# A change to a kernel

A Trainium2 kernel in raw Bass. Each change is traced through the code before it is run; then its result is given, and at the end why.

## The inputs

From the reference program:

~~~python
kernel_name = 'mk_vit_tower_d1_tok_img768_r4_277655'
~~~

The reference program's inputs, by name, type and shape:

~~~text
x: float32 [64, 3, 96, 96]
L0_tok_W: float32 [192, 768]
L0_tok_b: float32 [192]
L0_attn_Wq: float32 [192, 192]
L0_attn_bq: float32 [192]
L0_attn_Wk: float32 [192, 192]
L0_attn_bk: float32 [192]
L0_attn_Wv: float32 [192, 192]
L0_attn_bv: float32 [192]
L0_attn_Wo: float32 [192, 192]
L0_attn_g: float32 [16]
L0_ffn_Wg: float32 [8, 192]
L0_ffn_bg: float32 [8]
L0_ffn_Wqkv: float32 [576, 192]
L0_ffn_bqkv: float32 [576]
L0_ffn_Wproj: float32 [192, 192]
L0_ffn_bproj: float32 [192]
L0_ffn_A: float32 [8, 16, 192]
L0_ffn_ba: float32 [8, 16]
L0_ffn_Bm: float32 [8, 576, 16]
L0_ffn_bb: float32 [8, 576]
~~~

## The kernel

This version passes the check below. Parts that the changes do not touch are left out, as marked.

~~~python
import concourse.bass as bass
from concourse import mybir
from contextlib import ExitStack
# ... lines 4 to 9 stand in the diff
    TILES, P, CK, T = x_tiles.shape
    D = w_tok.shape[2]
    H = 12
# ... lines 13 to 35 stand in the diff
            return ctx.enter_context(nc.semaphore(name))
        tok_w = sb("tok_w", [P, CK, D])
# ... lines 38 to 45 stand in the diff
        qkv2_w1 = sb("qkv2_w1", [D2 + 1 + E, 3 * D])
        lora_w = sb("lora_w", [R, 3 * D])
        proj_w0 = sb("proj_w0", [P, D])
        proj_w1 = sb("proj_w1", [D2, D])
        proj_b = sb("proj_b", [T, D])
        ident = sb("ident", [P, P])
        keep = sb("keep", [T, T])
        g_sb = sb("g_sb", [T, 2 * DH])
        rope_sb = sb("rope_sb", [T, 2 * DH])
        rope = sb("rope", [T, 2 * DH])
        minus_half = sb("minus_half", [T, 2 * H])
        x_sb = [sb(f"x_sb{i}", [P, CK, T]) for i in range(2)]
# ... lines 58 to 67 stand in the diff
        rstd0 = sb("rstd0", [T, 1])
        xn = sb("xn", [T, 2 * P])
        xnT = sb("xnT", [P, 2, T])
        sq = sb("sq", [T, 2 * H, DH])
        ss = sb("ss", [T, 2 * H])
        ms = sb("ms", [T, 2 * H])
        rms = sb("rms", [T, 2 * H])
# ... lines 75 to 85 stand in the diff
        rstd1 = sb("rstd1", [T, 1])
        xc = sb("xc", [T, 2 * P])
        x2T = sb("x2T", [P, 2, T])
# ... lines 89 to 93 left out
        top = sb("top", [T, E])
        top2 = sb("top2", [T, E])
        rest = sb("rest", [T, 2 * E])
# ... lines 97 to 107 stand in the diff
        banks = [bank(f"bank{i}") for i in range(8)]
        ps_tok = banks[0][0:T, 0:D]
        ps_xnT = banks[0][:, D:D + 2 * T]
        ps_qk1 = banks[2][0:T, 0:2 * D]
        ps_gate = banks[2][0:T, 0:R + E]
        ps_qk2 = banks[2][0:T, 0:2 * D]
# ... lines 114 to 129 stand in the diff
        slots_in = sem("slots_in")
        zeros_set = sem("zeros_set")
        fills_set = sem("fills_set")
# ... lines 133 to 147 left out
        v1_copied = sem("v1_copied")
        sq_set = sem("sq_set")
        ss_set = sem("ss_set")
        ms_set = sem("ms_set")
        rms_set = sem("rms_set")
# ... lines 153 to 166 stand in the diff
        h1_set = sem("h1_set")
        h1b_set = sem("h1b_set")
        stat1_set = sem("stat1_set")
# ... lines 170 to 184 left out
        combine_set = sem("combine_set")
        hw_set = sem("hw_set")
        catT_done = sem("catT_done")
# ... lines 188 to 211 stand in the diff
                self.eng, self.n, self.parity = eng, n, parity
                self.fixed = isinstance(n, int)
            def works(self, stage):
                return not self.fixed or 0 <= self.n - stage < TILES
            def par(self, stage):
                return (self.parity + stage) % 2
            def began(self, stage, back=0):
                return not self.fixed or self.n - stage - back >= 0
            def upto(self, stage, back=0):
                count = self.n - stage + (1 - back)
                return min(count, TILES) if self.fixed else count
# ... lines 223 to 234 left out
        block = ctx.enter_context(nc.Block())
        @block.sync
        def _(sp):
            sp.dma_start(tok_w[:, :, :], w_tok).then_inc(weights_in, 16)
            for dst, src in ((tok_b, b_tok.broadcast_to([T, D])), (ident, identity)):
                sp.dma_start(dst[:, :], src).then_inc(consts_in, 16)
            sp.dma_start(x_sb[0][:, :, :], x_tiles[0]).then_inc(x_in[0], 16)
# ... lines 242 to 253 stand in the diff
                sp.wait_ge(tok_done, 2 * m + (k - 1))
                sp.dma_start(x_sb[k][:, :, :], x_pairs[m, k]).then_inc(x_in[k], 16)
            def store(m, k):
                sp.wait_ge(out_set, 2 * m + (k + 1))
                sp.dma_start(out_pairs[m, k], out_sb[k][:, :]).then_inc(out_stored, 16)
            load(1, 0)
            load(1, 1)
            with sp.Fori(FIRST // 2, TILES // 2) as m:
# ... lines 262 to 266 left out
            sp.wait_ge(out_stored, 16 * TILES)
        @block.tensor
        def _(pe):
            def transpose(dst, src):
                n = src.shape[0]
                return nc.tensor.transpose(dst, src, ident[0:n, 0:n])
            def tokens(s):
                pe.wait_ge(x_in[s.parity], s.patches())
                if s.began(0, 1):
                    pe.wait_ge(xnT_copied, s.upto(0, 1))
                for c in range(CK):
                    mm = nc.tensor.matmul(ps_tok, x_sb[s.par(0)][:, c, :], tok_w[:, c, :],
                                          start=(c == 0), stop=(c == CK - 1))
                mm.then_inc(tok_done, 1)
            def turn_xn(s):
                pe.wait_ge(xn_set, s.upto(0))
                for c in range(2):
                    mm = transpose(ps_xnT[:, c * T:(c + 1) * T], xn[:, c * P:(c + 1) * P])
                mm.then_inc(xnT_done, 1)
            def project1(s):
                pe.wait_ge(xnT_copied, s.upto(0))
                if s.began(2, 1):
                    pe.wait_ge(slot2_set, s.upto(2, 1))
                if s.began(2):
                    pe.wait_ge(hw_set, s.upto(2))
                for sem_, dst, c0, c1 in ((qk1_done, ps_qk1, 0, 2 * D), (v1_done, ps_v1, 2 * D, 3 * D)):
                    nc.tensor.matmul(dst, xnT[:, 0, :], qkv1_w0[:, c0:c1], start=True, stop=False)
                    nc.tensor.matmul(dst, xnT[0:D2 + 1, 1, :], qkv1_w1[:, c0:c1],
                                     start=False, stop=True).then_inc(sem_, 1)
            def turn_slot1(s, i):
                if i == 0:
# ... lines 298 to 339 stand in the diff
                    pe.wait_ge(catT_copied, s.upto(2, 1))
                pe.wait_ge(v1_copied, s.upto(1))
                for c in range(2):
                    mm = transpose(ps_x2T[:, c * T:(c + 1) * T], xc[:, c * P:(c + 1) * P])
                mm.then_inc(x2T_done, 1)
            def gate(s):
                pe.wait_ge(x2T_copied, s.upto(2))
                if s.began(2, 1):
                    pe.wait_ge(slot2_set, s.upto(2, 1))
                pe.wait_ge(qk1_copied, s.upto(1))
                nc.tensor.matmul(ps_gate, x2T[:, 0, :], gate_w0[:, :], start=True, stop=False)
                nc.tensor.matmul(ps_gate, x2T[0:D2 + 1, 1, :], gate_w1[:, :],
                                 start=False, stop=True).then_inc(gate_done, 1)
            def turn_cat(s):
                pe.wait_ge(combine_set, s.upto(2))
                pe.wait_ge(hw_set, s.upto(2))
                pe.wait_ge(v1_copied, s.upto(0))
                transpose(ps_x2T[:, 0:T], xc[:, P:2 * P])
                transpose(ps_x2T[:, T:2 * T], hw[:, :, :].rearrange("t e r -> t (e r)"))\
                    .then_inc(catT_done, 1)
            def project2(s):
                pe.wait_ge(catT_copied, s.upto(2))
                pe.wait_ge(qk1_copied, s.upto(0))
                if s.began(3):
                    pe.wait_ge(pT_copied[2], s.upto(3))
                for sem_, dst, c0, c1 in ((qk2_done, ps_qk2, 0, 2 * D), (v2_done, ps_v2, 2 * D, 3 * D)):
                    nc.tensor.matmul(dst, x2T[:, 0, :], qkv2_w0[:, c0:c1], start=True, stop=False)
                    nc.tensor.matmul(dst, catT[0:D2 + 1 + E, 0, :], qkv2_w1[:, c0:c1],
                                     start=False, stop=False)
                    nc.tensor.matmul(dst, catT[:, 1, :], lora_w[:, c0:c1],
                                     start=False, stop=True).then_inc(sem_, 1)
            def turn_slot2(s, i):
                if i == 0:
# ... lines 373 to 394 stand in the diff
                if i == 0:
                    pe.wait_ge(v2_copied, s.upto(3))
                elif i == 1:
                    pe.wait_ge(shift_set[3], s.upto(3))
                else:
                    pe.wait_ge(pT_copied[i - 2], s.upto(3))
                for g in range(HR):
                    mm = transpose(ps_pT[i][:, g * T:(g + 1) * T], prob[:, i * HR + g, :])
                mm.then_inc(pT_done[i], 1)
            def values2(s):
                pe.wait_ge(pT_copied[3], s.upto(3))
# ... lines 406 to 415 stand in the diff
                transpose(ps_z2T[:, 0:T], z[:, 0:P])
# ... lines 417 to 423 stand in the diff
            def step(s):
# ... lines 425 to 437 stand in the diff
                if s3: turn_prob(s, 0)
                if s0: project1(s)
                if s1: scores1(s, 3)
                if s3: turn_prob(s, 1)
                if s2: turn_cat(s)
                if s3: turn_prob(s, 2)
# ... lines 444 to 453 stand in the diff
        @block.scalar
        def _(act):
            copy = nc.scalar.copy
            def copy_xnT(s):
                act.wait_ge(xnT_done, s.upto(0))
                copy(xnT[:, :, :], ps_xnT.rearrange("p (c t) -> p c t", c=2)).then_inc(xnT_copied, 1)
            def copy_qk1(s):
                act.wait_ge(qk1_done, s.upto(0))
                if s.began(0, 2):
                    act.wait_ge(qkn_set, s.upto(0, 2))
# ... lines 464 to 490 stand in the diff
                    act.wait_ge(qk2_done, s.upto(2, 1))
                if s.began(2, 1):
                    act.wait_ge(v2_done, s.upto(2, 1))
                copy(x2T[:, :, :], ps_x2T.rearrange("p (c t) -> p c t", c=2)).then_inc(x2T_copied, 1)
            def router_exp(s):
                act.wait_ge(nmax_set, s.upto(2))
                if s.began(2, 1):
# ... lines 498 to 500 left out
            def copy_catT(s):
                act.wait_ge(catT_done, s.upto(2))
                copy(catT[:, :, :], ps_x2T.rearrange("p (c t) -> p c t", c=2)).then_inc(catT_copied, 1)
# ... lines 504 to 520 stand in the diff
                nc.scalar.activation(heads, heads, ACT.Exp, scale=SM_SCALE).then_inc(prob_set[g], 1)
            def copy_probT(s, g):
# ... lines 523 to 531 stand in the diff
                copy(z2T[0:D2, 1, :], ps_z2T[0:D2, T:2 * T]).then_inc(z2T_copied, 1)
# ... lines 533 to 539 stand in the diff
                if s1: squares(s, 0)
                if s3: probs(s, 2)
                if s2: router_exp(s)
                if s1: squares(s, 1)
                if s0: copy_xnT(s)
                if s3: probs(s, 3)
                if s1: squares(s, 2)
                if s3: copy_probT(s, 0)
                if s0: copy_qk1(s)
# ... lines 549 to 563 stand in the diff
        def _(dve):
            def embed(s):
                dve.wait_ge(tok_done, s.upto(0))
                if s.began(0, 2):
                    dve.wait_ge(h1_set, s.upto(0, 2))
                if s.began(0, 1):
                    dve.wait_ge(xn_set, s.upto(0, 1))
                nc.vector.tensor_tensor(h0[s.par(0)][:, :], ps_tok, tok_b[:, :], ALU.add).then_inc(h0_set, 1)
            def stats(s, stage, src, src_sem, stat, stat_sem):
                dve.wait_ge(src_sem, s.upto(stage))
                nc.vector.bn_stats(stat[:, :], src[:, :]).then_inc(stat_sem, 1)
            def moments(mv, stat, mv_sem):
                nc.vector.bn_aggr(mv[:, :], stat[:, :]).then_inc(mv_sem, 1)
            def variance(s, stage, mv, mv_sem, var, var_sem):
                dve.wait_ge(mv_sem, s.upto(stage))
                nc.vector.tensor_scalar(var[:, :], mv[:, 1:2], LN_EPS, None, ALU.add).then_inc(var_sem, 1)
            def normalize0(s):
                dve.wait_ge(rstd0_set, s.upto(0))
                if s.began(0, 1):
                    dve.wait_ge(xnT_done, s.upto(0, 1))
                nc.vector.tensor_scalar(xn[:, 0:D], h0[s.par(0)][:, :], mv0[:, 0:1], rstd0[:, 0:1],
                                        ALU.subtract, ALU.mult).then_inc(xn_set, 1)
            def normalize1(s):
                dve.wait_ge(rstd1_set, s.upto(1))
                if s.began(1, 1):
                    dve.wait_ge(catT_done, s.upto(1, 1))
                nc.vector.tensor_scalar(xc[:, 0:D], h1[s.par(1)][:, :], mv1[:, 0:1], rstd1[:, 0:1],
                                        ALU.subtract, ALU.mult).then_inc(xc_set, 1)
            def head_sums(s):
                dve.wait_ge(sq_set, s.upto(0))
                nc.vector.tensor_reduce(ss[:, :], sq[:, :, :], AX.X, ALU.add).then_inc(ss_set, 1)
                dve.wait_ge(ss_set, s.upto(0))
                nc.vector.tensor_scalar(ms[:, :], ss[:, :], 1.0 / DH, RMS_EPS, ALU.mult, ALU.add)\
                    .then_inc(ms_set, 1)
            def head_norm(s):
                dve.wait_ge(rms_set, s.upto(1))
                if s.began(1, 1):
                    dve.wait_ge(own_set, s.upto(1, 1))
                nc.vector.tensor_tensor(qkn[:, :, :], qk1[s.par(1)][:, :, :],
                                        rms[:, :].unsqueeze(2).broadcast_to([T, 2 * H, DH]),
                                        ALU.mult).then_inc(qkn_set, 1)
# ... lines 605 to 611 stand in the diff
                    table = rope[:, DH + i * HALF:DH + (i + 1) * HALF].unsqueeze(1)
                    op = nc.vector.tensor_tensor(other[:, :, dst], qkn[:, :, src],
                                                 table.broadcast_to([T, 2 * H, HALF]), ALU.mult)
                op.then_inc(other_set, 1)
# ... lines 616 to 624 stand in the diff
                    dve.wait_ge(xc_set, s.upto(1, 2))
                if s.began(1, 2):
                    dve.wait_ge(h1b_set, s.upto(1, 2))
                nc.vector.tensor_tensor(h1[s.par(1)][:, :], ps_y1, h0[s.par(1)][:, :], ALU.add)\
# ... lines 629 to 633 left out
            def route(s):
# ... lines 635 to 645 left out
                nc.vector.tensor_tensor(picked[:, :], ex[:, 0:E], rest[:, 0:E], ALU.subtract)\
# ... lines 647 to 657 left out
            def shift(s, g):
                dve.wait_ge(s2_done[g], s.upto(3))
                heads = slice(g * HR, (g + 1) * HR)
                scores = ps_s2[g].rearrange("t (h k) -> t h k", h=HR)
                nc.vector.tensor_reduce(smax[:, heads], scores, AX.X, ALU.max).then_inc(smax_set[g], 1)
                dve.wait_ge(smax_set[g], s.upto(3))
                if s.began(3, 1):
                    dve.wait_ge(pT_done[g], s.upto(3, 1))
                nc.vector.tensor_tensor(prob[:, heads, :], scores,
                                        smax[:, heads].unsqueeze(2).broadcast_to([T, HR, T]),
                                        ALU.subtract).then_inc(shift_set[g], 1)
            def copy_probT(s, g):
                dve.wait_ge(pT_done[g], s.upto(3))
                nc.vector.tensor_copy(probT[:, g * HR:(g + 1) * HR, :],
# ... lines 672 to 679 stand in the diff
                                        rden[:, :].unsqueeze(2).broadcast_to([T, H, DH]),
                                        ALU.mult).then_inc(z2_set, 1)
            def residual2(s):
                dve.wait_ge(y2_done, s.upto(3))
                dve.wait_ge(h1b_set, s.upto(3))
                if s.began(3, 1):
                    dve.wait_ge(out_stored, s.upto(3, 1) * 16)
                nc.vector.tensor_tensor(out_sb[s.par(3)][:, :], ps_y2, h1b[s.par(3)][:, :], ALU.add)\
                    .then_inc(out_set, 1)
            def step(s):
                s0, s1, s2, s3 = (s.works(k) for k in range(STAGES))
                if s0:
# ... lines 692 to 703 stand in the diff
                if s3: shift(s, 3)
                if s2: route(s)
                if s3: copy_probT(s, 1)
                if s0: head_sums(s)
                if s3: copy_probT(s, 3)
                if s1:
                    residual1(s)
                    stats(s, 1, h1[s.par(1)], h1_set, stat1, stat1_set)
                    dve.wait_ge(stat1_set, s.upto(1))
                if s3: divide(s)
                if s1:
# ... lines 715 to 722 stand in the diff
            nc.vector.memset(top2[:, :], -1.0)
            for i in range(2):
                nc.vector.memset(v2[i][:, :, DH:DH + 1], 1.0)
# ... lines 726 to 728 left out
            dve.wait_ge(weights_in, 16 * WEIGHTS)
            run(dve, step)
        @block.gpsimd
        def _(pool):
            def rstd0_(s):
                pool.wait_ge(var0_set, s.upto(0))
                if s.began(0, 1):
# ... lines 736 to 738 left out
            def rstd1_(s):
                pool.wait_ge(var1_set, s.upto(1))
                if s.began(1, 1):
# ... lines 742 to 744 left out
            def square_qk(s):
                pool.wait_ge(qk1_copied, s.upto(0))
                if s.began(0, 1):
                    pool.wait_ge(ss_set, s.upto(0, 1))
                q = qk1[s.par(0)][:, :, :]
                nc.gpsimd.tensor_tensor(sq[:, :, :], q, q, ALU.mult).then_inc(sq_set, 1)
            def rms_(s):
                pool.wait_ge(ms_set, s.upto(0))
                if s.began(0, 1):
                    pool.wait_ge(qkn_set, s.upto(0, 1))
                nc.gpsimd.tensor_tensor(rms[:, :], ms[:, :], minus_half[:, :], ALU.pow)\
                    .then_inc(rms_set, 1)
# ... lines 757 to 763 stand in the diff
            def mask(s, g):
                pool.wait_ge(square_set[g], s.upto(1))
                heads = pat[:, g * HR:(g + 1) * HR, :]
                nc.gpsimd.tensor_tensor(heads, heads, keep[:, :].unsqueeze(1).broadcast_to([T, HR, T]),
                                        ALU.mult).then_inc(pat_set[g], 1)
            def add_bias(s):
                pool.wait_ge(h1_set, s.upto(1))
                if s.began(1, 2):
                    pool.wait_ge(out_set, s.upto(1, 2))
                nc.gpsimd.tensor_tensor(h1b[s.par(1)][:, :], h1[s.par(1)][:, :], proj_b[:, :], ALU.add)\
                    .then_inc(h1b_set, 1)
            def step(s):
                s0, s1, _, _ = (s.works(k) for k in range(STAGES))
                if s0: rstd0_(s)
                if s1: own_half(s); mask(s, 0); mask(s, 1); mask(s, 2)
                if s0: square_qk(s)
# ... lines 780 to 790 stand in the diff
def kernel(**inputs):
    import numpy as np
    import concourse.bacc as bacc
    from concourse.bass_utils import run_bass_kernel_spmd
    IMG, C, SIDE, PATCH, PER_TILE = 64, 3, 96, 16, 3
    H, DH, D, BASE = 12, 16, 192, 512.0
    N = SIDE // PATCH
    S = N * N
    TILES = -(-IMG // PER_TILE)
    T = PER_TILE * S
    x = np.asarray(inputs["x"])
    starts = [min(PER_TILE * t, IMG - PER_TILE) for t in range(TILES)]
    xt = x.reshape(IMG, C, N, PATCH, N, PATCH).transpose(1, 3, 5, 0, 2, 4).reshape(-1, 128, IMG, S)
    x_tiles = np.stack([xt[:, :, a:a + PER_TILE] for a in starts])
# ... lines 805 to 811 stand in the diff
    def strips_qkv(a):
        return np.concatenate([strips(a[:D]), strips(a[D:2 * D]), a[2 * D:]], 0)
    g["L0_ffn_Wqkv"] = strips_qkv(g["L0_ffn_Wqkv"])
    g["L0_ffn_bqkv"] = strips_qkv(g["L0_ffn_bqkv"])
    g["L0_ffn_bb"] = np.stack([strips_qkv(a) for a in g["L0_ffn_bb"]])
    g["L0_ffn_Bm"] = np.stack([strips_qkv(a) for a in g["L0_ffn_Bm"]])
    row = lambda n: g[n].reshape(1, -1)
    w_tok = g["L0_tok_W"].T.reshape(-1, 128, D).transpose(1, 0, 2)
    w_qkv1 = np.concatenate([np.concatenate([g["L0_attn_W" + c].T for c in "qkv"], 1),
                             np.concatenate([row("L0_attn_b" + c) for c in "qkv"], 1)], 0)
    a = g["L0_ffn_A"].reshape(-1, D)
    w_gate = np.concatenate([np.concatenate([a.T, g["L0_ffn_Wg"].T], 1),
# ... lines 824 to 829 stand in the diff
    at = np.arange(T)
    freqs = np.outer((at % S).astype(np.float32), inv).astype(np.float32)
    cos, sin = np.cos(freqs), np.sin(freqs)
    rope_rows = np.concatenate([cos, cos, sin, -sin], 1).astype(np.float32)
# ... lines 834 to 846 stand in the diff
    arrays = {n: np.ascontiguousarray(v) for n, v in arrays.items()}
    args = {n: nc.dram_tensor("in_" + n, v.shape, mybir.dt.from_np(v.dtype), kind="ExternalInput").ap()
            for n, v in arrays.items()}
    args["out"] = nc.dram_tensor("out_h", (TILES, T, D), mybir.dt.float32, kind="ExternalOutput").ap()
    vit_tower(nc, **args)
    r = run_bass_kernel_spmd(nc, [{"in_" + n: v for n, v in arrays.items()}], core_ids=[0])
    h = r.results[0]["out_h"].reshape(TILES, PER_TILE, S, D)
    own = PER_TILE * (TILES - 1) - starts[-1]
    return np.concatenate([h[:-1].reshape(-1, S, D), h[-1, own:]], 0)
~~~

## The check

Each version is built for the chip and then run in the instruction-level simulator with its race detector on. The run must end, and the outputs must be finite and agree with the reference within bounds. A version can fail by a data race, a semaphore race, a deadlock, NaN or inf, wrong values, a read of memory that it has not written, or a refusal by the build. The simulator fills memory that was never written with NaN and refuses most reads of bytes that still belong to an earlier tile.

## Change 1, to the kernel above

~~~diff
--- before.py
+++ after.py
@@ -4,6 +4,7 @@
 def vit_tower(nc, x_tiles, w_tok, b_tok, w_qkv1, w_o1, g_rows, rope_rows, causal_keep,
               w_gate, w_qkv2, w_lora, w_proj, b_proj, image_rows, identity, out):
     fp32 = mybir.dt.float32
+    fp32r = mybir.dt.float32r
     ALU = mybir.AluOpType
     ACT = mybir.ActivationFunctionType
     AX = mybir.AxisListType
@@ -13,23 +14,27 @@
     DH = D // H
     HALF = DH // 2
     D2 = D - P
-    HG = 3
-    HPG = H // HG
-    SLOT = P // HPG
-    ROUNDS = HPG
-    HR = HG
+    SLOT = 64
+    STRIPS = P // SLOT
+    GROUPS = H // STRIPS
+    HR = 3
+    ROUNDS = H // HR
+    VSLOT = 32
+    VSTRIPS = P // VSLOT
+    VGROUPS = H // VSTRIPS
     E = 8
     R = w_lora.shape[0]
     RANK = R // E
-    KX = DH + 3
+    SPLIT = 3 * DH
+    KX = SPLIT + 3
     LN_EPS = 1e-5
     RMS_EPS = 1e-6
     LORA_SCALE = 2.0
     SM_SCALE = DH ** -0.5
     STAGES = 4
     with ExitStack() as ctx:
-        def sb(name, shape):
-            return ctx.enter_context(nc.sbuf_tensor(name, shape, fp32))
+        def sb(name, shape, dtype=fp32):
+            return ctx.enter_context(nc.sbuf_tensor(name, shape, dtype))
         def bank(name):
             return ctx.enter_context(nc.psum_tensor(name, [P, 512], fp32))
         def sem(name):
@@ -38,8 +43,7 @@
         tok_b = sb("tok_b", [T, D])
         qkv1_w0 = sb("qkv1_w0", [P, 3 * D])
         qkv1_w1 = sb("qkv1_w1", [D2 + 1, 3 * D])
-        o1_w0 = sb("o1_w0", [P, D])
-        o1_w1 = sb("o1_w1", [D2, D])
+        o1_w = sb("o1_w", [P, VGROUPS, D])
         gate_w0 = sb("gate_w0", [P, R + E])
         gate_w1 = sb("gate_w1", [D2 + 1, R + E])
         qkv2_w0 = sb("qkv2_w0", [P, 3 * D])
@@ -58,10 +62,10 @@
         out_sb = [sb(f"out_sb{i}", [T, D]) for i in range(2)]
         h0 = [sb(f"h0_{i}", [T, D]) for i in range(2)]
         qk1 = [sb(f"qk1_{i}", [T, 2 * H, DH]) for i in range(2)]
-        v1 = [sb(f"v1_{i}", [T, D]) for i in range(2)]
+        v1 = [sb(f"v1_{i}", [T, H, VSLOT]) for i in range(2)]
         h1 = [sb(f"h1_{i}", [T, D]) for i in range(2)]
         h1b = [sb(f"h1b_{i}", [T, D]) for i in range(2)]
-        v2 = [sb(f"v2_{i}", [T, H, DH + 1]) for i in range(2)]
+        v2 = [sb(f"v2_{i}", [T, H, VSLOT]) for i in range(2)]
         stat0 = sb("stat0", [T, 6])
         mv0 = sb("mv0", [T, 2])
         var0 = sb("var0", [T, 1])
@@ -75,11 +79,11 @@
         qkn = sb("qkn", [T, 2 * H, DH])
         own = sb("own", [T, 2 * H, DH])
         other = sb("other", [T, 2 * H, DH])
-        slot1 = sb("slot1", [T, 2 * H, SLOT])
-        qk1T = sb("qk1T", [P, 2, HG, T])
+        qkr = sb("qkr", [T, 2 * H, DH])
+        slot1 = sb("slot1", [T, 2 * H, SLOT], fp32r)
+        qk1T = sb("qk1T", [P, 2, GROUPS, T], fp32r)
         pat = sb("pat", [T, H, T])
-        z1 = sb("z1", [T, D])
-        z1T = sb("z1T", [P, 2, T])
+        z1T = sb("z1T", [P, VGROUPS, T])
         stat1 = sb("stat1", [T, 6])
         mv1 = sb("mv1", [T, 2])
         var1 = sb("var1", [T, 1])
@@ -97,11 +101,12 @@
         picked = sb("picked", [T, E])
         hw = sb("hw", [T, E, RANK])
         catT = sb("catT", [P, 2, T])
-        slot2 = sb("slot2", [T, 2 * H, SLOT])
-        qk2T = sb("qk2T", [P, 2, HG, T])
+        slot2 = sb("slot2", [T, 2 * H, SLOT], fp32r)
+        qk2T = sb("qk2T", [P, 2, GROUPS, T], fp32r)
         smax = sb("smax", [T, H])
         prob = sb("prob", [T, H, T])
         probT = sb("probT", [T, H, T])
+        zsT = sb("zsT", [P, VGROUPS, T])
         rden = sb("rden", [T, H])
         z2 = sb("z2", [T, H, DH])
         z2T = sb("z2T", [P, 2, T])
@@ -114,16 +119,16 @@
         ps_v1 = banks[1][0:T, 0:D]
         ps_x2T = banks[1][:, D:D + 2 * T]
         ps_v2 = banks[7][0:T, 0:D]
-        ps_slot1T = [banks[3][:, 0:HG * T], banks[4][:, 0:HG * T]]
+        ps_slot1T = [banks[3 + i % 2][:, 0:HR * T] for i in range(4)]
         ps_s1 = [banks[3 + i % 2][0:T, 0:HR * T] for i in range(ROUNDS)]
-        ps_z1 = banks[4][0:T, 0:D]
-        ps_z1T = banks[4][:, D:D + 2 * T]
+        ps_z1T = banks[4][:, 0:VGROUPS * T]
         ps_y1 = banks[3][0:T, 0:D]
-        ps_slot2T = [banks[5][:, 0:HG * T], banks[6][:, 0:HG * T]]
+        ps_slot2T = [banks[5 + i % 2][:, 0:HR * T] for i in range(4)]
         ps_s2 = [banks[5 + i % 2][0:T, 0:HR * T] for i in range(ROUNDS)]
         ps_pT = [banks[7 - i % 2][0:T, 0:HR * T] for i in range(ROUNDS)]
-        ps_z2 = banks[6][0:T, 0:H * (DH + 1)]
-        ps_z2T = banks[6][:, 256:256 + 2 * T]
+        ps_zsT = banks[6][:, 0:VGROUPS * T]
+        ps_zs = banks[5][0:T, 0:H * VSLOT]
+        ps_z2T = banks[6][:, 0:2 * T]
         ps_y2 = banks[5][0:T, 0:D]
         weights_in = sem("weights_in")
         consts_in = sem("consts_in")
@@ -153,14 +158,14 @@
         qkn_set = sem("qkn_set")
         own_set = sem("own_set")
         other_set = sem("other_set")
+        qkr_set = sem("qkr_set")
+        high1_set = sem("high1_set")
         slot1_set = sem("slot1_set")
-        slot1T_done = [sem(f"slot1T_done{i}") for i in range(2)]
-        slot1T_copied = [sem(f"slot1T_copied{i}") for i in range(2)]
+        slot1T_done = [sem(f"slot1T_done{i}") for i in range(4)]
+        slot1T_copied = [sem(f"slot1T_copied{i}") for i in range(4)]
         s1_done = [sem(f"s1_done{i}") for i in range(ROUNDS)]
         square_set = [sem(f"square_set{i}") for i in range(ROUNDS)]
         pat_set = [sem(f"pat_set{i}") for i in range(ROUNDS)]
-        z1_done = sem("z1_done")
-        z1_copied = sem("z1_copied")
         z1T_done = sem("z1T_done")
         z1T_copied = sem("z1T_copied")
         y1_done = sem("y1_done")
@@ -188,24 +193,27 @@
         catT_copied = sem("catT_copied")
         qk2_done = sem("qk2_done")
         v2_done = sem("v2_done")
+        high2_set = sem("high2_set")
         slot2_set = sem("slot2_set")
         v2_copied = sem("v2_copied")
-        slot2T_done = [sem(f"slot2T_done{i}") for i in range(2)]
-        slot2T_copied = [sem(f"slot2T_copied{i}") for i in range(2)]
+        slot2T_done = [sem(f"slot2T_done{i}") for i in range(4)]
+        slot2T_copied = [sem(f"slot2T_copied{i}") for i in range(4)]
         s2_done = [sem(f"s2_done{i}") for i in range(ROUNDS)]
         smax_set = [sem(f"smax_set{i}") for i in range(ROUNDS)]
         shift_set = [sem(f"shift_set{i}") for i in range(ROUNDS)]
         prob_set = [sem(f"prob_set{i}") for i in range(ROUNDS)]
         pT_done = [sem(f"pT_done{i}") for i in range(ROUNDS)]
         pT_copied = [sem(f"pT_copied{i}") for i in range(ROUNDS)]
-        z2_done = sem("z2_done")
+        zsT_done = sem("zsT_done")
+        zsT_copied = sem("zsT_copied")
+        zs_done = sem("zs_done")
         rden_set = sem("rden_set")
         z2_set = sem("z2_set")
         z2T_done = sem("z2T_done")
         z2T_copied = sem("z2T_copied")
         y2_done = sem("y2_done")
         out_set = sem("out_set")
-        WEIGHTS = 13
+        WEIGHTS = 12
         CONSTS = 5
         class Step:
             def __init__(self, eng, n, parity):
@@ -242,12 +250,13 @@
             for dst, src in ((qkv1_w0, w_qkv1[0:P]), (qkv1_w1, w_qkv1[P:D + 1])):
                 sp.dma_start(dst[:, :], src).then_inc(weights_in, 16)
             sp.dma_start(x_sb[1][:, :, :], x_tiles[1]).then_inc(x_in[1], 16)
-            for dst, src in ((o1_w0, w_o1[0:P]), (o1_w1, w_o1[P:D]), (gate_w0, w_gate[0:P]),
+            for dst, src in ((gate_w0, w_gate[0:P]),
                              (gate_w1, w_gate[P:D + 1]), (qkv2_w0, w_qkv2[0:P]),
                              (qkv2_w1, w_qkv2[P:D + 1 + E]), (lora_w, w_lora),
                              (proj_w0, w_proj[0:P]), (proj_w1, w_proj[P:D]),
                              (proj_b, b_proj.broadcast_to([T, D]))):
                 sp.dma_start(dst[:, :], src).then_inc(weights_in, 16)
+            sp.dma_start(o1_w[:, :, :], w_o1).then_inc(weights_in, 16)
             x_pairs = x_tiles.rearrange("(m k) p c t -> m k p c t", k=2)
             out_pairs = out.rearrange("(m k) t d -> m k t d", k=2)
             def load(m, k):
@@ -298,42 +307,44 @@
                     pe.wait_ge(slot1_set, s.upto(1))
                     if s.began(1, 1):
                         pe.wait_ge(h1_set, s.upto(1, 1))
-                else:
+                elif i == 1:
                     if s.began(1, 1):
                         pe.wait_ge(z1T_copied, s.upto(1, 1))
-                for g in range(HG):
-                    src = slot1[:, i * H + g * HPG:i * H + (g + 1) * HPG, :].rearrange("t h d -> t (h d)")
+                else:
+                    pe.wait_ge(slot1T_copied[i - 2], s.upto(1))
+                for g in range(HR):
+                    p = i % 2 * H + STRIPS * (i // 2 * HR + g)
+                    src = slot1[:, p:p + STRIPS, :].bitcast(fp32).rearrange("t h d -> t (h d)")
                     mm = transpose(ps_slot1T[i][:, g * T:(g + 1) * T], src)
                 mm.then_inc(slot1T_done[i], 1)
             def scores1(s, i):
-                pe.wait_ge(slot1T_copied[0], s.upto(1))
-                pe.wait_ge(slot1T_copied[1], s.upto(1))
-                if i >= 2:
+                pe.wait_ge(slot1T_copied[i // 2 * 2 + 1], s.upto(1))
+                if i < 2:
+                    pe.wait_ge(slot1T_copied[i + 2], s.upto(1))
+                else:
                     pe.wait_ge(square_set[i - 2], s.upto(1))
-                r = slice(i * SLOT, i * SLOT + DH)
+                r = slice(i % 2 * SLOT, i % 2 * SLOT + SPLIT)
                 for g in range(HR):
-                    mm = nc.tensor.matmul(ps_s1[i][:, g * T:(g + 1) * T], qk1T[r, 1, g, :],
-                                          qk1T[r, 0, g, :], start=True, stop=True)
+                    mm = nc.tensor.matmul(ps_s1[i][:, g * T:(g + 1) * T], qk1T[r, 1, i // 2 * HR + g, :],
+                                          qk1T[r, 0, i // 2 * HR + g, :], start=True, stop=True)
                 mm.then_inc(s1_done[i], 1)
             def values1(s):
                 pe.wait_ge(square_set[3], s.upto(1))
                 for i in range(ROUNDS):
                     pe.wait_ge(pat_set[i], s.upto(1))
                     for h in range(i * HR, (i + 1) * HR):
-                        mm = nc.tensor.matmul(ps_z1[:, h * DH:(h + 1) * DH], pat[:, h, :],
-                                              v1[s.par(1)][:, h * DH:(h + 1) * DH],
+                        g, j = h // VSTRIPS, h % VSTRIPS
+                        mm = nc.tensor.matmul(ps_z1T[j * VSLOT:(j + 1) * VSLOT, g * T:(g + 1) * T],
+                                              v1[s.par(1)][:, h, :], pat[:, h, :],
                                               start=True, stop=True)
-                mm.then_inc(z1_done, 1)
-            def turn_z1(s):
-                pe.wait_ge(z1_copied, s.upto(1))
-                transpose(ps_z1T[:, 0:T], z1[:, 0:P])
-                transpose(ps_z1T[0:D2, T:2 * T], z1[:, P:D]).then_inc(z1T_done, 1)
+                mm.then_inc(z1T_done, 1)
             def output1(s):
                 pe.wait_ge(z1T_copied, s.upto(1))
                 pe.wait_ge(square_set[2], s.upto(1))
-                nc.tensor.matmul(ps_y1, z1T[:, 0, :], o1_w0[:, :], start=True, stop=False)
-                nc.tensor.matmul(ps_y1, z1T[0:D2, 1, :], o1_w1[:, :],
-                                 start=False, stop=True).then_inc(y1_done, 1)
+                for g in range(VGROUPS):
+                    mm = nc.tensor.matmul(ps_y1, z1T[:, g, :], o1_w[:, g, :],
+                                          start=(g == 0), stop=(g == VGROUPS - 1))
+                mm.then_inc(y1_done, 1)
             def turn_x2(s):
                 pe.wait_ge(xc_set, s.upto(2))
                 if s.began(2, 1):
@@ -373,22 +384,26 @@
                     pe.wait_ge(slot2_set, s.upto(3))
                     if s.began(3, 1):
                         pe.wait_ge(out_set, s.upto(3, 1))
-                else:
+                elif i == 1:
                     if s.began(3, 1):
                         pe.wait_ge(z2T_copied, s.upto(3, 1))
-                for g in range(HG):
-                    src = slot2[:, i * H + g * HPG:i * H + (g + 1) * HPG, :].rearrange("t h d -> t (h d)")
+                else:
+                    pe.wait_ge(slot2T_copied[i - 2], s.upto(3))
+                for g in range(HR):
+                    p = i % 2 * H + STRIPS * (i // 2 * HR + g)
+                    src = slot2[:, p:p + STRIPS, :].bitcast(fp32).rearrange("t h d -> t (h d)")
                     mm = transpose(ps_slot2T[i][:, g * T:(g + 1) * T], src)
                 mm.then_inc(slot2T_done[i], 1)
             def scores2(s, i):
-                pe.wait_ge(slot2T_copied[0], s.upto(3))
-                pe.wait_ge(slot2T_copied[1], s.upto(3))
-                if i >= 2:
+                pe.wait_ge(slot2T_copied[i // 2 * 2 + 1], s.upto(3))
+                if i < 2:
+                    pe.wait_ge(slot2T_copied[i + 2], s.upto(3))
+                else:
                     pe.wait_ge(shift_set[i - 2], s.upto(3))
-                r = slice(i * SLOT, i * SLOT + KX)
+                r = slice(i % 2 * SLOT, i % 2 * SLOT + KX)
                 for g in range(HR):
-                    mm = nc.tensor.matmul(ps_s2[i][:, g * T:(g + 1) * T], qk2T[r, 0, g, :],
-                                          qk2T[r, 1, g, :], start=True, stop=True)
+                    mm = nc.tensor.matmul(ps_s2[i][:, g * T:(g + 1) * T], qk2T[r, 0, i // 2 * HR + g, :],
+                                          qk2T[r, 1, i // 2 * HR + g, :], start=True, stop=True)
                 mm.then_inc(s2_done[i], 1)
             def turn_prob(s, i):
                 pe.wait_ge(prob_set[i], s.upto(3))
@@ -406,10 +421,17 @@
                 for i in range(ROUNDS):
                     pe.wait_ge(pT_copied[i], s.upto(3))
                     for h in range(i * HR, (i + 1) * HR):
-                        mm = nc.tensor.matmul(ps_z2[:, h * (DH + 1):(h + 1) * (DH + 1)],
-                                              probT[:, h, :], v2[s.par(3)][:, h, :],
+                        g, j = h // VSTRIPS, h % VSTRIPS
+                        mm = nc.tensor.matmul(ps_zsT[j * VSLOT:(j + 1) * VSLOT, g * T:(g + 1) * T],
+                                              v2[s.par(3)][:, h, :], probT[:, h, :],
                                               start=True, stop=True)
-                mm.then_inc(z2_done, 1)
+                mm.then_inc(zsT_done, 1)
+            def turn_zs(s):
+                pe.wait_ge(zsT_copied, s.upto(3))
+                pe.wait_ge(shift_set[2], s.upto(3))
+                for g in range(VGROUPS):
+                    mm = transpose(ps_zs[:, g * P:(g + 1) * P], zsT[:, g, :])
+                mm.then_inc(zs_done, 1)
             def turn_z2(s):
                 pe.wait_ge(z2_set, s.upto(3))
                 z = z2[:, :, :].rearrange("t h d -> t (h d)")
@@ -417,7 +439,6 @@
                 transpose(ps_z2T[0:D2, T:2 * T], z[:, P:D]).then_inc(z2T_done, 1)
             def output2(s):
                 pe.wait_ge(z2T_copied, s.upto(3))
-                pe.wait_ge(shift_set[2], s.upto(3))
                 nc.tensor.matmul(ps_y2, z2T[:, 0, :], proj_w0[:, :], start=True, stop=False)
                 nc.tensor.matmul(ps_y2, z2T[0:D2, 1, :], proj_w1[:, :],
                                  start=False, stop=True).then_inc(y2_done, 1)
@@ -425,13 +446,14 @@
                 s0, s1, s2, s3 = (s.works(k) for k in range(STAGES))
                 if s3: turn_slot2(s, 0); turn_slot2(s, 1)
                 if s0: tokens(s)
+                if s3: turn_slot2(s, 2); turn_slot2(s, 3)
+                if s1: turn_slot1(s, 0); turn_slot1(s, 1)
                 if s3: scores2(s, 0); scores2(s, 1)
-                if s1: turn_slot1(s, 0); turn_slot1(s, 1)
+                if s1: turn_slot1(s, 2); turn_slot1(s, 3)
                 if s2: turn_x2(s)
-                if s1: scores1(s, 0)
                 if s3: scores2(s, 2)
+                if s1: scores1(s, 0); scores1(s, 1)
                 if s2: gate(s)
-                if s1: scores1(s, 1)
                 if s3: scores2(s, 3)
                 if s0: turn_xn(s)
                 if s1: scores1(s, 2)
@@ -444,10 +466,9 @@
                 if s1: values1(s)
                 if s3: turn_prob(s, 3)
                 if s2: project2(s)
-                if s1: turn_z1(s)
                 if s3: values2(s)
                 if s1: output1(s)
-                if s3: turn_z2(s); output2(s)
+                if s3: turn_zs(s); turn_z2(s); output2(s)
             pe.wait_ge(weights_in, 16 * WEIGHTS)
             pe.wait_ge(consts_in, 16 * CONSTS)
             run(pe, step)
@@ -464,27 +485,34 @@
                 copy(qk1[s.par(0)][:, :, :].rearrange("t h d -> t (h d)"), ps_qk1).then_inc(qk1_copied, 1)
                 act.wait_ge(v1_done, s.upto(0))
                 if s.began(0, 2):
-                    act.wait_ge(z1_done, s.upto(0, 2))
-                copy(v1[s.par(0)][:, :], ps_v1).then_inc(v1_copied, 1)
+                    act.wait_ge(z1T_done, s.upto(0, 2))
+                copy(v1[s.par(0)][:, :, 0:DH], ps_v1.rearrange("t (h d) -> t h d", d=DH)).then_inc(v1_copied, 1)
+            def high_parts(slot, src, out_sem):
+                q, k = slot[:, 0:H, :], slot[:, H:2 * H, :]
+                for dst, part in ((q[:, :, 0:DH], 0), (q[:, :, 2 * DH:3 * DH], 0),
+                                  (k[:, :, 0:DH], 1), (k[:, :, DH:2 * DH], 1)):
+                    op = copy(dst, src[:, part * H:(part + 1) * H, :])
+                op.then_inc(out_sem, 1)
+            def high1(s):
+                act.wait_ge(qkr_set, s.upto(1))
+                if s.began(1, 1):
+                    act.wait_ge(slot1T_done[3], s.upto(1, 1))
+                high_parts(slot1, qkr[:, :, :], high1_set)
             def copy_slot1T(s, i):
                 act.wait_ge(slot1T_done[i], s.upto(1))
-                copy(qk1T[:, i, :, :], ps_slot1T[i].rearrange("p (g t) -> p g t", g=HG))\
-                    .then_inc(slot1T_copied[i], 1)
+                copy(qk1T[:, i % 2, i // 2 * HR:(i // 2 + 1) * HR, :],
+                     ps_slot1T[i].rearrange("p (g t) -> p g t", g=HR)).then_inc(slot1T_copied[i], 1)
             def squares(s, g):
                 act.wait_ge(s1_done[g], s.upto(1))
                 if g == 0:
                     if s.began(1, 1):
-                        act.wait_ge(z1_done, s.upto(1, 1))
+                        act.wait_ge(z1T_done, s.upto(1, 1))
                 nc.scalar.activation(pat[:, g * HR:(g + 1) * HR, :],
                                      ps_s1[g].rearrange("t (h k) -> t h k", h=HR),
                                      ACT.Square, scale=1.0 / DH).then_inc(square_set[g], 1)
-            def copy_z1(s):
-                act.wait_ge(z1_done, s.upto(1))
-                copy(z1[:, :], ps_z1).then_inc(z1_copied, 1)
             def copy_z1T(s):
                 act.wait_ge(z1T_done, s.upto(1))
-                copy(z1T[:, 0, :], ps_z1T[:, 0:T])
-                copy(z1T[0:D2, 1, :], ps_z1T[0:D2, T:2 * T]).then_inc(z1T_copied, 1)
+                copy(z1T[:, :, :], ps_z1T.rearrange("p (g t) -> p g t", g=VGROUPS)).then_inc(z1T_copied, 1)
             def copy_x2T(s):
                 act.wait_ge(x2T_done, s.upto(2))
                 if s.began(2, 1):
@@ -504,17 +532,17 @@
             def copy_qkv2(s):
                 act.wait_ge(qk2_done, s.upto(2))
                 if s.began(3):
-                    act.wait_ge(slot2T_done[1], s.upto(3))
-                copy(slot2[:, :, 0:DH], ps_qk2.rearrange("t (h d) -> t h d", d=DH)).then_inc(slot2_set, 1)
+                    act.wait_ge(slot2T_done[3], s.upto(3))
+                high_parts(slot2, ps_qk2.rearrange("t (h d) -> t h d", d=DH), high2_set)
                 act.wait_ge(v2_done, s.upto(2))
                 if s.began(2, 2):
-                    act.wait_ge(z2_done, s.upto(2, 2))
+                    act.wait_ge(zsT_done, s.upto(2, 2))
                 copy(v2[s.par(2)][:, :, 0:DH], ps_v2.rearrange("t (h d) -> t h d", d=DH))\
                     .then_inc(v2_copied, 1)
             def copy_slot2T(s, i):
                 act.wait_ge(slot2T_done[i], s.upto(3))
-                copy(qk2T[:, i, :, :], ps_slot2T[i].rearrange("p (g t) -> p g t", g=HG))\
-                    .then_inc(slot2T_copied[i], 1)
+                copy(qk2T[:, i % 2, i // 2 * HR:(i // 2 + 1) * HR, :],
+                     ps_slot2T[i].rearrange("p (g t) -> p g t", g=HR)).then_inc(slot2T_copied[i], 1)
             def probs(s, g):
                 act.wait_ge(shift_set[g], s.upto(3))
                 heads = prob[:, g * HR:(g + 1) * HR, :]
@@ -523,9 +551,12 @@
                 act.wait_ge(pT_done[g], s.upto(3))
                 if g == 0:
                     if s.began(3, 1):
-                        act.wait_ge(z2_done, s.upto(3, 1))
+                        act.wait_ge(zsT_done, s.upto(3, 1))
                 copy(probT[:, g * HR:(g + 1) * HR, :],
                      ps_pT[g].rearrange("t (h k) -> t h k", h=HR)).then_inc(pT_copied[g], 1)
+            def copy_zsT(s):
+                act.wait_ge(zsT_done, s.upto(3))
+                copy(zsT[:, :, :], ps_zsT.rearrange("p (g t) -> p g t", g=VGROUPS)).then_inc(zsT_copied, 1)
             def copy_z2T(s):
                 act.wait_ge(z2T_done, s.upto(3))
                 copy(z2T[:, 0, :], ps_z2T[:, 0:T])
@@ -533,7 +564,9 @@
             def step(s):
                 s0, s1, s2, s3 = (s.works(k) for k in range(STAGES))
                 if s3: copy_slot2T(s, 0); copy_slot2T(s, 1)
-                if s1: copy_slot1T(s, 0); copy_slot1T(s, 1)
+                if s1: high1(s)
+                if s3: copy_slot2T(s, 2); copy_slot2T(s, 3)
+                if s1: copy_slot1T(s, 0); copy_slot1T(s, 1); copy_slot1T(s, 2); copy_slot1T(s, 3)
                 if s3: probs(s, 0)
                 if s2: copy_x2T(s)
                 if s3: probs(s, 1)
@@ -549,15 +582,15 @@
                 if s1: squares(s, 3)
                 if s2: copy_catT(s)
                 if s3: copy_probT(s, 2)
-                if s1: copy_z1(s)
+                if s1: copy_z1T(s)
                 if s2: copy_qkv2(s)
-                if s1: copy_z1T(s)
-                if s3: copy_z2T(s)
+                if s3: copy_zsT(s); copy_z2T(s)
             act.dma_start(g_sb[:, :], g_rows.broadcast_to([T, 2 * DH])).then_inc(consts_in, 16)
             act.dma_start(rope_sb[:, :], rope_rows).then_inc(consts_in, 16)
             act.dma_start(keep[:, :], causal_keep).then_inc(consts_in, 16)
             for i in range(2):
-                act.dma_start(slot2[:, i * H:(i + 1) * H, DH:SLOT], image_rows[:, i]).then_inc(slots_in, 16)
+                act.dma_start(slot2[:, i * H:(i + 1) * H, SPLIT:SLOT].bitcast(fp32), image_rows[:, i]).then_inc(slots_in, 16)
+            act.wait_ge(zeros_set, 8)
             act.wait_ge(slots_in, 16 * 2)
             run(act, step)
         @block.vector
@@ -605,7 +638,7 @@
             def rotate(s):
                 dve.wait_ge(qkn_set, s.upto(1))
                 if s.began(1, 1):
-                    dve.wait_ge(slot1_set, s.upto(1, 1))
+                    dve.wait_ge(qkr_set, s.upto(1, 1))
                 for i in range(2):
                     dst = slice(i * HALF, (i + 1) * HALF)
                     src = slice((1 - i) * HALF, (2 - i) * HALF)
@@ -616,9 +649,22 @@
                 dve.wait_ge(other_set, s.upto(1))
                 dve.wait_ge(own_set, s.upto(1))
                 if s.began(1, 1):
-                    dve.wait_ge(slot1T_done[1], s.upto(1, 1))
-                nc.vector.tensor_tensor(slot1[:, :, 0:DH], own[:, :, :], other[:, :, :], ALU.add)\
-                    .then_inc(slot1_set, 1)
+                    dve.wait_ge(high1_set, s.upto(1, 1))
+                nc.vector.tensor_tensor(qkr[:, :, :], own[:, :, :], other[:, :, :], ALU.add)\
+                    .then_inc(qkr_set, 1)
+            def low_parts(slot, src):
+                for i in range(2):
+                    heads = slice(i * H, (i + 1) * H)
+                    op = nc.vector.tensor_tensor(
+                        slot[:, heads, (i + 1) * DH:(i + 2) * DH], src[:, heads, :],
+                        slot[:, heads, 0:DH].bitcast(fp32), ALU.subtract)
+                return op
+            def low1(s):
+                dve.wait_ge(high1_set, s.upto(1))
+                low_parts(slot1, qkr[:, :, :]).then_inc(slot1_set, 1)
+            def low2(s):
+                dve.wait_ge(high2_set, s.upto(2))
+                low_parts(slot2, ps_qk2.rearrange("t (h d) -> t h d", d=DH)).then_inc(slot2_set, 1)
             def residual1(s):
                 dve.wait_ge(y1_done, s.upto(1))
                 if s.began(1, 2):
@@ -672,8 +718,8 @@
                                       ps_pT[g].rearrange("t (h k) -> t h k", h=HR))\
                     .then_inc(pT_copied[g], 1)
             def divide(s):
-                dve.wait_ge(z2_done, s.upto(3))
-                z = ps_z2.rearrange("t (h d) -> t h d", d=DH + 1)
+                dve.wait_ge(zs_done, s.upto(3))
+                z = ps_zs.rearrange("t (h d) -> t h d", d=VSLOT)
                 nc.vector.reciprocal(rden[:, :], z[:, :, DH]).then_inc(rden_set, 1)
                 dve.wait_ge(rden_set, s.upto(3))
                 nc.vector.tensor_tensor(z2[:, :, :], z[:, :, 0:DH],
@@ -692,12 +738,12 @@
                     embed(s)
                     stats(s, 0, h0[s.par(0)], h0_set, stat0, stat0_set)
                     dve.wait_ge(stat0_set, s.upto(0))
-                if s3: shift(s, 0)
+                if s1: head_norm(s)
                 if s0:
                     moments(mv0, stat0, mv0_set)
                     variance(s, 0, mv0, mv0_set, var0, var0_set)
-                if s1: head_norm(s); rotate(s)
-                if s3: shift(s, 1)
+                if s1: rotate(s); low1(s)
+                if s3: shift(s, 0); shift(s, 1)
                 if s0: normalize0(s)
                 if s3: shift(s, 2)
                 if s2: router_max(s)
@@ -715,8 +761,9 @@
                     moments(mv1, stat1, mv1_set)
                     variance(s, 1, mv1, mv1_set, var1, var1_set)
                     normalize1(s)
+                if s2: low2(s)
                 if s3: residual2(s)
-            dve.wait_ge(zeros_set, 4)
+            dve.wait_ge(zeros_set, 8)
             nc.vector.memset(xn[:, D:D + 1], 1.0)
             nc.vector.memset(xc[:, D:D + 1], 1.0)
             nc.vector.memset(ex[:, E:2 * E], -1.0)
@@ -757,7 +804,7 @@
             def own_half(s):
                 pool.wait_ge(qkn_set, s.upto(1))
                 if s.began(1, 1):
-                    pool.wait_ge(slot1_set, s.upto(1, 1))
+                    pool.wait_ge(qkr_set, s.upto(1, 1))
                 nc.gpsimd.tensor_tensor(own[:, :, :], qkn[:, :, :],
                                         rope[:, 0:DH].unsqueeze(1).broadcast_to([T, 2 * H, DH]),
                                         ALU.mult).then_inc(own_set, 1)
@@ -780,11 +827,13 @@
                 if s1: mask(s, 3)
                 if s0: rms_(s)
                 if s1: rstd1_(s); add_bias(s)
+            for z in v1 + v2:
+                nc.gpsimd.memset(z[:, :, :], 0.0).then_inc(zeros_set, 1)
             for z in (xn, xc):
                 nc.gpsimd.memset(z[:, :], 0.0).then_inc(zeros_set, 1)
-            nc.gpsimd.memset(slot1[:, :, :], 0.0).then_inc(zeros_set, 1)
+            nc.gpsimd.memset(slot1[:, :, :].bitcast(fp32), 0.0).then_inc(zeros_set, 1)
             nc.gpsimd.memset(minus_half[:, :], -0.5).then_inc(zeros_set, 1)
-            pool.wait_ge(zeros_set, 4)
+            pool.wait_ge(zeros_set, 8)
             pool.wait_ge(rope_set, 1)
             pool.wait_ge(weights_in, 16 * WEIGHTS)
             run(pool, step)
@@ -805,7 +854,7 @@
     x_tiles = x_tiles.transpose(0, 2, 1, 3, 4).reshape(TILES, 128, -1, T)
     g = {n: np.asarray(a) for n, a in inputs.items() if n != "x"}
     def strips(a):
-        return a.reshape(4, 3, DH, -1).transpose(1, 0, 2, 3).reshape(a.shape)
+        return a.reshape(2, 2, 3, DH, -1).transpose(0, 2, 1, 3, 4).reshape(a.shape)
     for c in "qk":
         for n in ("L0_attn_W", "L0_attn_b"):
             g[n + c] = strips(g[n + c])
@@ -824,6 +873,8 @@
                              np.concatenate([row("L0_ffn_ba"), row("L0_ffn_bg")], 1)], 0)
     w_qkv2 = np.concatenate([g["L0_ffn_Wqkv"].T, row("L0_ffn_bqkv"), g["L0_ffn_bb"]], 0)
     w_lora = g["L0_ffn_Bm"].transpose(0, 2, 1).reshape(-1, 3 * D)
+    w_o1 = np.zeros((4, 32, H // 4, D), np.float32)
+    w_o1[:, 0:DH] = g["L0_attn_Wo"].T.reshape(H // 4, 4, DH, D).transpose(1, 2, 0, 3)
     gain = g["L0_attn_g"]
     g_rows = np.concatenate([gain, gain[DH // 2:], gain[:DH // 2]]).reshape(1, -1)
     inv = (1.0 / BASE ** (np.arange(0, DH, 2, dtype=np.float32) / DH)).astype(np.float32)
@@ -834,13 +885,13 @@
     same = (at[:, None] // S) == (at[None, :] // S)
     causal_keep = (same & (at[:, None] <= at[None, :])).astype(np.float32)
     image = (at[:, None] // S == np.arange(PER_TILE)[None, :]).astype(np.float32)
-    image_rows = np.zeros((T, 2, H, 32 - DH), np.float32)
+    image_rows = np.zeros((T, 2, H, 64 - 3 * DH), np.float32)
     image_rows[:, 0, :, 0:PER_TILE] = image[:, None, :]
-    image_rows[:, 1, :, 0:PER_TILE] = (1.0 - image[:, None, :]) * np.float32(-1e30)
+    image_rows[:, 1, :, 0:PER_TILE] = (1.0 - image[:, None, :]) * np.float32(-2.0 ** 99)
     identity = np.eye(128, dtype=np.float32)
     nc = bacc.Bacc("TRN2", target_bir_lowering=False, num_devices=1)
     arrays = dict(x_tiles=x_tiles, w_tok=w_tok, b_tok=row("L0_tok_b"), w_qkv1=w_qkv1,
-                  w_o1=g["L0_attn_Wo"].T, g_rows=g_rows, rope_rows=rope_rows,
+                  w_o1=w_o1.reshape(128, H // 4, D), g_rows=g_rows, rope_rows=rope_rows,
                   causal_keep=causal_keep, w_gate=w_gate, w_qkv2=w_qkv2, w_lora=w_lora,
                   w_proj=g["L0_ffn_Wproj"].T, b_proj=row("L0_ffn_bproj"),
                   image_rows=image_rows, identity=identity)
~~~

### Trace

1. Hunks in the diff's order.
 - New `fp32r`. `SLOT=64`, `STRIPS=2`, `GROUPS=6`, `HR=3`, `ROUNDS=4`, `VSLOT=32`, `VSTRIPS=4`, `VGROUPS=3`, `SPLIT=48`, `KX=51`.
 - One `o1_w` replaces two tensors. `v1`, `v2` become [T,12,32]; `qkr`, `zsT` are added; `z1` goes; `slot1/2`, `qk1T/qk2T` become fp32r.
 - PSUM: four `ps_slot1T` on banks 3/4, four `ps_slot2T` on 5/6, `ps_z1T` on 4, `ps_zsT` and `ps_z2T` on 6, `ps_zs` on 5.
 - Semaphores: `qkr_set`, `high1_set`, `high2_set`, four-entry slot lists, `zsT_*`, `zs_done`; `WEIGHTS=12`.
 - PE: four turns per stage, strip-based scores, transposed values, `turn_zs`, new order.
 - ACT: `high_parts`, `copy_zsT`, new order. DVE: `low1`, `low2`, moved `head_norm` and `shift(s, 0)`. Pool: more memsets, count 8.
 - Host: `strips`, `w_o1`, `image_rows`.

2. Counts. `weights_in`: `tok_w` 1, `qkv1` 2, list 8, `o1_w` 1, total 12, equal to `WEIGHTS`. `zeros_set`: `v1 + v2` 4, `xn, xc` 2, `slot1` 1, `minus_half` 1, total 8; the DVE, ACT and Pool waits all say 8.

3. Shapes. `ps_z1T` and `ps_zsT` take 3·108=324 columns, `ps_zs` 12·32=384, slot turns 324: each at most 512 fp32, one bank. `image_rows` last dim is 64−48=16, which matches `SPLIT:SLOT`. `w_o1` reshapes to [128,3,192], as `o1_w` is. SBUF growth is about 18 KiB on a footprint well below 208 KiB.

4. Is the head order consistent? `turn_slot1` i takes `p = i % 2 * H + STRIPS * (i // 2 * HR + g)`: i=0 gives q slots 0,2,4; i=1 gives k slots 12,14,16; i=3 gives k slots 18,20,22. Score round i uses strip i%2 of group 3·(i//2)+g, so slot 2·(3·(i//2)+g)+i%2. `reshape(2, 2, 3, DH, -1).transpose(0, 2, 1, 3, 4)` sends head 6a+3b+c to slot 6a+2c+b; with a=i//2, b=i%2, c=g the head is 3i+g. That is the head at which `pat[:, g * HR...]` and `v1[:, h, :]` use it.

5. The split. `high_parts` writes q columns 0:16 and 32:48, k columns 0:16 and 16:32. `low_parts` writes q 16:32 and k 32:48. The dot product is hh + lh + hl. Only the low·low term and the rounding of the low parts are dropped, which is small against fp32. The mask uses 1.0 and −2^99, both powers of two, so rounding does not alter them. Stage 1 stops at row 48; stage 2 goes to 51 and takes in the three image rows.

6. Are new operands legal? Both score operands are fp32r tensors written by ACT copies into fp32r; the transposes bitcast to fp32, to match `ident`. The image DMA is bitcast to fp32, so no cast arises on the ACT queue. `low2` has one PSUM input and one SBUF input; the Trainium skill's PSUM page allows one PSUM tensor input for VectorE. Score slices start at partitions 0 and 64. Value outputs have M=32 at 0, 32, 64, 96, legal column tiles. No refused operand is seen.

7. Are the padding bytes written? `v1` and `v2` are zeroed whole by Pool. DVE puts ones in `v2` column 16 after `dve.wait_ge(zeros_set, 8)`; ACT writes columns 0:16 after its own wait. Columns 17:31 therefore stay zero. `slot1` columns 48:64 are zero from Pool; `slot2` columns 48:64 come by DMA behind `slots_in`. All 128 partitions of `ps_zsT` are written: j runs over four quadrants, g over three column blocks. h = 4g+j puts head h at column 32h of `ps_zs`, where `divide` reads it; column 16 holds the denominator.

8. Does `start=True` in one bank wipe neighbours in `values1`? Each matmul is a complete group; clearing bits does not change data, and none accumulates afterwards. Closed. `output1` is a three-term group alone in bank 3.

9. Banks 3 and 4. `turn_slot1(0)` waits `h1_set` of the previous tile (y1 read); turn 2 waits `slot1T_copied[0]`; scores 0 waits copied[1] and [2]; scores 2 waits copied[3] and `square_set[0]`; `output1` waits `square_set[2]`. Bank 4: turn 1 waits `z1T_copied`, turn 3 copied[1], scores 1 copied[1] and [3], scores 3 `square_set[1]`, `values1` `square_set[3]`. Scores 2 needs copies 2 and 3; ACT issues them in that order and is strict FIFO. The row-64 scores write bank 4 and the row-0 scores bank 3, so no two row tiles of the scores share a bank.

10. Banks 5 and 6. Turn 0 waits `out_set`; scores 2 waits `shift_set[0]`; `turn_zs` waits `shift_set[2]`. `output2` lost its shift wait, but `turn_zs` precedes it on PE and its `z2_set` chain shows `divide` finished with `ps_zs`. Bank 6: turn 1 waits `z2T_copied`; the prob turns wait `shift_set[3]` and `pT_copied[1]`; `values2` waits `pT_copied[3]`. `turn_z2` overwrites `ps_zsT` only after `z2_set`, which follows `zs_done`, which follows `zsT_copied`. Closed.

11. `ps_qk2` in bank 2 has a second reader, DVE in `low2`. ACT and DVE cannot read together, since `low2` waits `high2_set`, on the last of four in-order copies. `project1` and `gate` wait `slot2_set`, now raised by DVE after both readers. Closed.

12. Reuse of SBUF. `high1` waits `slot1T_done[3]` of the previous tile; that turn followed `slot1_set`, so `low1` had ended too. `slot2` is guarded likewise by `slot2T_done[3]`. `qkr` is rewritten after `high1_set`, and its other reader `low1` raises `slot1_set`, which PE waits for ahead of `output1`, whose `y1_done` DVE waits for in `residual1`. `own` and `other` wait `qkr_set`, the combine that reads them. `qk1T`, `z1T`, `zsT` are rewritten after a PE increment issued behind their old readers, and the PE page states that matmuls complete in program order. `v1` (parity) waits `z1T_done` two back, `v2` `zsT_done` two back.

13. Deadlock at a middle step n, top. PE: slot2 turns 0,1, `tokens`, then turns 2,3 on ACT's first copies. DVE `embed` waits `tok_done`, then `head_norm`, `variance`, `rotate`. Pool `rstd0_` needs `var0_set`, which DVE issues before waiting on `own_set`. ACT `high1` needs `qkr_set`, which does not depend on slot2 copies 2,3; ACT then serves those. DVE `low1` raises `slot1_set` and PE turns slot1 0,1. `scores2(0),(1)` follow, then turns 2,3, which ACT copies in sequence. `shift(s, 0)` after `low1` needs `s2_done[0]`, already reachable. No cycle.

14. Deadlock, middle and bottom. PE `scores1(2)` needs `square_set[0]`; ACT reaches `squares(0)` after probs 0,1, which need DVE shifts 0,1 and so only `scores2(0),(1)`. DVE `normalize0` precedes `shift(2)`, so `turn_xn` is fed. At the bottom PE runs `values1`, `turn_prob(3)`, `project2`, `values2`, `output1`, `turn_zs`. ACT runs `copy_z1T`, `copy_qkv2` (needs `project2`), `copy_zsT`. DVE runs `residual1`, `divide`, `normalize1`, `low2`, `residual2`. Each wait points backwards in that order. Step 0 has only stage 0, and `began` guards drop absent predecessors; in the drain steps the counts stop at `TILES`.

15. Semaphore ownership: every new semaphore is raised by one engine in order, and `slot2_set` moved wholly from ACT to DVE. A partial count of `zeros_set` is not used in the printed lines.

16. Weighing. No printed line leaves an unordered access, an unwritten byte or a cycle. The riskiest new access is DVE's second read of `ps_qk2` in bank 2, closed by `dve.wait_ge(high2_set, s.upto(2))` and by PE's waits on `slot2_set`. The remaining doubt lies in builder rules for fp32r that the Trainium skill does not state. The forecast is a pass.

Verdict before the run: it passes the check (chance of passing: 80 in 100).

### Result

The version passed the check.

## Why change 1 passed

A near version deadlocked:

~~~text
DeadlockException: Deadlock detected!
simulate(): machine quiescent with 9 timeline(s) still parked — deadlock:
  Core 0: DVE waits for PE, PE waits for DVE.
  The program has branches, so an instruction said to be still to come may never run.
  Core 0: DVE is stuck at I-1867 (TensorReduce, kernel.py:708): s2_done0 (Sem190) is 0 and must be >= 1. PE I-349 (Matmult, kernel.py:405) would add 1, but comes 10 instructions after I-337, where PE is stuck; 5 more instructions would add to it.
[cut]
~~~

From that version to this one:

~~~diff
--- before.py
+++ after.py
@@ -739,11 +739,10 @@
                     stats(s, 0, h0[s.par(0)], h0_set, stat0, stat0_set)
                     dve.wait_ge(stat0_set, s.upto(0))
-                if s3: shift(s, 0)
+                if s1: head_norm(s)
                 if s0:
                     moments(mv0, stat0, mv0_set)
                     variance(s, 0, mv0, mv0_set, var0, var0_set)
-                if s1: head_norm(s); rotate(s)
-                if s3: shift(s, 1)
-                if s1: low1(s)
+                if s1: rotate(s); low1(s)
+                if s3: shift(s, 0); shift(s, 1)
                 if s0: normalize0(s)
                 if s3: shift(s, 2)
~~~

The easiest place to break is the DVE order against the PE order.

PE runs `if s1: turn_slot1(s, 0); turn_slot1(s, 1)` before `if s3: scores2(s, 0); scores2(s, 1)`, and turn 0 waits on `slot1_set`. After this change only `low1` on DVE raises `slot1_set`. `shift(s, 0)` waits on `s2_done[0]`, which `scores2(s, 0)` raises. So DVE must issue `low1` before that wait, and `if s1: rotate(s); low1(s)` ahead of `if s3: shift(s, 0); shift(s, 1)` does so.

The near version had `if s3: shift(s, 0)` ahead of `head_norm`, `rotate` and `low1`. Its message has DVE at `TensorReduce` with `s2_done0` 0 where 1 is needed, while PE I-349, which would add 1, comes 10 instructions after I-337, where PE is stuck. "DVE waits for PE, PE waits for DVE" fits the pair `slot1_set` and `s2_done[0]`. The PE wait at I-337 is not printed, so turn 0's wait on `slot1_set` is likely rather than named.

The deciding rule comes from the code and the message: each engine stops in its own program order at an unmet wait, so a wait must not stand ahead of the instruction that the other engine needs first. Chip behaviour is not run.

The trace in hindsight. Step 13 decided it: `low1` raises `slot1_set`, PE turns slot1 0 and 1, then `scores2(0),(1)` and `shift(s, 0)` follow. That is exactly the order the near version lacked. Step 16 named the second read of `ps_qk2` in bank 2 as the riskiest access; that read is sound, but the near run shows the queue order was the tighter spot.

One number is loose. Step 3's "about 18 KiB" recounts to 17,568 bytes per partition, about 17.2 KiB; the conclusion stands.

The pass settles step 16's open doubt about fp32r rules for this check's build, and supports steps 13 and 14 on deadlock. It does not settle anything on the chip.

To carry over. When a change makes one engine produce what another engine's queue now needs earlier, write both program orders side by side and check that no wait ahead of the producer depends on work behind the consumer.
